# Moving the C product of one state slice per tile from GpSimd to VectorE, with the state carry-over adapted

A Trainium2 kernel in raw Bass, reviewed for correctness before it was run.

## The reference

~~~python
import numpy as np
import jax
import jax.numpy as jnp
def _softmax(x, axis=-1):
    return jax.nn.softmax(x, axis=axis)
def _gelu(x):
    return jax.nn.gelu(x, approximate=True)
def _silu(x):
    return jax.nn.silu(x)
def _sigmoid(x):
    return jax.nn.sigmoid(x)
def _layernorm(x, axis=-1, eps=1e-05):
    m = jnp.mean(x, axis=axis, keepdims=True)
    v = jnp.var(x, axis=axis, keepdims=True)
    return (x - m) / jnp.sqrt(v + eps)
def _scatter_add(tgt, idx, src, axis=0):
    return tgt.at[idx].add(src)
def _segment_sum(src, seg, n):
    return jax.ops.segment_sum(src, seg, n)
kernel_name = 'mk_macaron_d1_jaxref_r2_d80416'
def setup_inputs(seed: int=0):
    np.random.seed(seed)
    _w = jnp.asarray
    def _L0_attn_setup():
        import jax, jax.numpy as jnp
        import numpy as np
        BSZ, T, D, N, R = (2, 1024, 1024, 16, 128)
        key = jax.random.key(seed)
        ks = jax.random.split(key, 5)
        x = jax.random.normal(ks[0], (BSZ, T, D), dtype=jnp.float32)
        W_xproj = jax.random.normal(ks[1], (R + 2 * N, D), dtype=jnp.float32) * 0.02
        W_dt = jax.random.normal(ks[2], (D, R), dtype=jnp.float32) * 0.02
        b_dt = jnp.exp(jax.random.uniform(ks[3], (D,), minval=np.log(0.001), maxval=np.log(0.1)).astype(jnp.float32))
        A_log = jax.random.normal(ks[4], (D, N), dtype=jnp.float32) * 0.01
        D_param = jnp.ones((D,), dtype=jnp.float32)
        return {'x': x, 'W_xproj': W_xproj, 'W_dt': W_dt, 'b_dt': b_dt, 'A_log': A_log, 'D_param': D_param}
    _L0_attn_in = _L0_attn_setup()
    def _L0_ffn_setup():
        import jax, jax.numpy as jnp
        import numpy as np
        TOPK = 4
        key = jax.random.key(seed)
        k_x, k_a, k_b, k_w, k_bias = jax.random.split(key, 5)
        b, s, h, j, a, r = (4, 1024, 1024, 1024, 64, 16)
        x = jax.random.normal(k_x, (b, s, h), dtype=jnp.float32)
        A = jax.random.normal(k_a, (a, r, h), dtype=jnp.float32) * 0.02
        B = jax.random.normal(k_b, (a, j, r), dtype=jnp.float32) * 0.02
        W = jax.random.normal(k_w, (j, h), dtype=jnp.float32) * 0.02
        bias = jax.random.normal(k_bias, (j,), dtype=jnp.float32) * 0.02
        return {'x': x, 'A': A, 'B': B, 'W': W, 'bias': bias}
    _L0_ffn_in = _L0_ffn_setup()
    _d = {'L0_attn_x': _L0_attn_in['x'], 'L0_attn_W_xproj': _L0_attn_in['W_xproj'], 'L0_attn_W_dt': _L0_attn_in['W_dt'], 'L0_attn_b_dt': _L0_attn_in['b_dt'], 'L0_attn_A_log': _L0_attn_in['A_log'], 'L0_attn_D_param': _L0_attn_in['D_param'], 'L0_ffn_A': _L0_ffn_in['A'], 'L0_ffn_B': _L0_ffn_in['B'], 'L0_ffn_W': _L0_ffn_in['W'], 'L0_ffn_bias': _L0_ffn_in['bias']}
    _x0 = _d['L0_attn_x']
    _d['L0_attn_x'] = jax.random.normal(jax.random.fold_in(jax.random.key(seed), 1), (2, 2048, 1024), dtype=_x0.dtype)
    del _x0
    return _d
def reference(L0_attn_x, L0_attn_W_xproj, L0_attn_W_dt, L0_attn_b_dt, L0_attn_A_log, L0_attn_D_param, L0_ffn_A, L0_ffn_B, L0_ffn_W, L0_ffn_bias):
    def _L0_attn_ref(x, W_xproj, W_dt, b_dt, A_log, D_param):
        import jax, jax.numpy as jnp
        import numpy as np
        BSZ, T, D, N, R = (2, 1024, 1024, 16, 128)
        r = W_dt.shape[1]
        n = A_log.shape[1]
        xz = jnp.einsum('btd,rd->btr', x, W_xproj)
        delta_r = xz[..., :r]
        B_mat = xz[..., r:r + n]
        C_mat = xz[..., r + n:]
        delta = jax.nn.softplus(jnp.einsum('btr,dr->btd', delta_r, W_dt) + b_dt)
        A = -jnp.exp(A_log)
        dA = jnp.exp(delta[..., None] * A)
        Bu = delta[..., None] * B_mat[:, :, None, :] * x[..., None]
        def step(h, inp):
            dA_t, Bu_t, C_t = inp
            h = dA_t * h + Bu_t
            y = jnp.sum(h * C_t[:, None, :], axis=-1)
            return (h, y)
        h0 = jnp.zeros((x.shape[0], x.shape[2], n), dtype=Bu.dtype)
        _, ys = jax.lax.scan(step, h0, (dA.swapaxes(0, 1), Bu.swapaxes(0, 1), C_mat.swapaxes(0, 1)))
        y = ys.swapaxes(0, 1)
        return y + x * D_param
    def _L0_ffn_ref(x, A, B, W, bias):
        import jax, jax.numpy as jnp
        import numpy as np
        TOPK = 4
        vecs = jnp.einsum('arh,bsh->bsar', A, x)
        arrows = jnp.linalg.norm(vecs, axis=-1)
        _, idx = jax.lax.top_k(arrows, TOPK)
        routes = jax.nn.one_hot(idx, arrows.shape[-1], dtype=x.dtype).sum(-2) / TOPK
        v = jnp.einsum('bsa,bsar->bsr', routes, vecs)
        delta = jnp.einsum('bsa,ajr,bsr->bsj', routes, B, v)
        base = jnp.einsum('bsh,jh->bsj', x, W) + bias
        return base + delta
    x = L0_attn_x
    x = x + 0.5 * _L0_ffn_ref(_layernorm(x, axis=-1), L0_ffn_A, L0_ffn_B, L0_ffn_W, L0_ffn_bias)
    x = x + _L0_attn_ref(_layernorm(x, axis=-1), L0_attn_W_xproj, L0_attn_W_dt, L0_attn_b_dt, L0_attn_A_log, L0_attn_D_param)
    x = x + 0.5 * _L0_ffn_ref(_layernorm(x, axis=-1), L0_ffn_A, L0_ffn_B, L0_ffn_W, L0_ffn_bias)
    return x
_drawn_inputs = setup_inputs
def setup_inputs(seed=0):
    import zlib
    import numpy as np
    out = dict(_drawn_inputs(seed))
    spreads = {'L0_attn_D_param': (1.0, 0.2)}
    factors = {'L0_attn_b_dt': 5.578, 'L0_attn_A_log': 8.0, 'L0_ffn_A': 3.11, 'L0_ffn_bias': 3.66}
    for name, (base, spread) in spreads.items():
        noise = np.random.default_rng([zlib.crc32(name.encode()), seed]).standard_normal(out[name].shape)
        drawn = base * np.exp(spread * noise) if base else spread * noise
        out[name] = jnp.asarray(drawn.astype(out[name].dtype))
    for name, factor in factors.items():
        out[name] = (out[name] * factor).astype(out[name].dtype)
    return out
~~~

## The kernel before

This version passed the check below.

Parts that the change does not touch are left out, as marked.

~~~python
import concourse.bass as bass
from concourse import mybir
from contextlib import ExitStack
P = 128
TOPK = 4
EPS = 1e-5
X_SCALE = 1024.0
V_SCALE = 2.0 ** -21
NH = 4
NPR = 3
NXT = 3
AHEAD = 10
LEAD = 14
MIX_END = 48
SCAN0 = 3
SCAN1 = 60
SIZES = ((2, 2, 4, 4, 4), (4, 4, 4, 2, 2))
class Unit:
    def __init__(self, u, kind, n):
        self.u, self.kind, self.p, self.h = u, kind, u % 2, u // 2
        self.w = n if kind == 1 else None
        self.v = n if kind == 2 else None
        self.slots = []
        self.block0, self.block1 = 0, 0
        self.sums = [[] for _ in range(18)]
        self.zs = {}
        self.after = None
        self.f1s, self.f2s, self.z_end = 0, 0, 0
class Chunk:
    def __init__(self, q, fresh, rows, tiles, row0, tile0):
        self.q, self.fresh, self.rows = q, fresh, rows
        self.width = rows * P
        self.parts = 4 // rows
        self.row0, self.row1 = row0, row0 + rows
        self.tile0, self.tile1 = tile0, tile0 + tiles
        self.group0, self.group1 = 4 * self.tile0, 4 * self.tile1
def chunks(KD):
    out, row, tile = [], 0, 0
    for sizes in SIZES:
        for n, rows in enumerate(sizes):
            c = Chunk(len(out), n == 0, rows, KD * rows // 4, row, tile)
            out.append(c)
            row, tile = c.row1, c.tile1
    return out
def plan(NF, CH):
    NGRP = CH[-1].group1
    NSL = NGRP + 3
    chunk_of_row = [c for c in CH for _ in range(c.rows)]
    first_tile = {c.tile0: c for c in CH}
    slot_unit, first = {}, 0
    for u in range(SCAN0, SCAN1):
        last = (u + 1 - SCAN0) * NGRP // (SCAN1 - SCAN0)
        for n in range(first, last):
            slot_unit[n] = (u, n - first)
        first = last
    for n in range(3):
        slot_unit[NGRP + n] = (SCAN1, n)
    us, w, v = [], 0, 0
    for u in range(2 * NF):
        mixed = (u - LEAD + 1) * (NF - LEAD) // (MIX_END - LEAD) + LEAD
        ready = v < NF and slot_unit[chunk_of_row[v].group1 + 2][0] <= u - 2
        if w < NF and (u < LEAD or w < mixed or not ready):
            us.append(Unit(u, 1, w)); w += 1
        else:
            assert ready, u
            us.append(Unit(u, 2, v)); v += 1
    for a in us[SCAN0:SCAN1]:
        a.block0 = (a.u - SCAN0) * 4 * NGRP // (SCAN1 - SCAN0)
        a.block1 = (a.u + 1 - SCAN0) * 4 * NGRP // (SCAN1 - SCAN0)
    us[SCAN1].block0, us[SCAN1].block1 = 4 * NGRP, 4 * NSL
    f1_at = [a.u for a in us if a.kind == 1]
    for n in range(NSL):
        us[slot_unit[n][0]].slots.append(n)
    for G in range(NGRP):
        due = 4 * G + 10
        a = next(a for a in us[SCAN0:] if due < a.block1)
        third = (due - a.block0) * 18 // (a.block1 - a.block0) - 1
        a.sums[11 if third in (12, 13) else max(third, 0)].append(G)
    NTL = CH[-1].tile1
    prev = (0, 0)
    for t in range(NTL):
        ready_at = f1_at[first_tile[t].row1 - 1] + 2 if t in first_tile else 0
        late_u, late_i = slot_unit[max(4 * t - AHEAD, 0)]
        at = (max(prev[0] + 1, ready_at), 0)
# ... lines 85 to 89 left out
        elif t > 2:
            u, i = slot_unit[4 * t - 6]
            assert at <= ((u, 0) if i == 0 else (u, 1) if i < 3 else (u + 1, 0)), (t, at)
        us[at[0]].zs[at[1]] = t
        prev = at
# ... lines 95 to 102 left out
def build(nc, x, AT, BT, WT, bias, WxT, WdtT, b_dt, A_log, D_par, out):
    f32, f16, bf16, i32 = mybir.dt.float32, mybir.dt.float16, mybir.dt.bfloat16, mybir.dt.int32
    ALU, ACT, AX = mybir.AluOpType, mybir.ActivationFunctionType, mybir.AxisListType
    RMAX = bass.bass_isa.ReduceOp.max
    BSZ, T, D = x.shape
    KD = D // P
    R16 = 16
    NE = AT.shape[1] // R16
    NS = 16
    NN = 4
    NJ = P // NN
    RX = WdtT.shape[0]
    NX = WxT.shape[1]
    NTOK = BSZ * T
    NF = NTOK // P
    CT = 4 * P
    HF = D // 2
    KB = KD // 2
    CH = chunks(KD)
    NGRP = CH[-1].group1
    NTL = CH[-1].tile1
# ... lines 124 to 128 left out
    x2_d = nc.dram_tensor("x2_scratch", (NTOK, D), f32, kind="Internal").ap()
    xnT_d = nc.dram_tensor("xnT_scratch", (NTOK, D), f32, kind="Internal").ap()
    yT_d = nc.dram_tensor("yT_scratch", (NTOK, D), f32, kind="Internal").ap()
    dr_d = nc.dram_tensor("delta_rank_scratch", (NTOK, P), f32, kind="Internal").ap()
    bc_d = nc.dram_tensor("bc_scratch", (2 * NS, NTOK), f32, kind="Internal").ap()
    bi_d = nc.dram_tensor("bias_scratch", (3, D), bf16, kind="Internal").ap()
    dd_d = nc.dram_tensor("delta_scratch", (NTL * 2 * P, CT), f32, kind="Internal").ap()
# ... lines 136 to 138 left out
    US = plan(NF, CH)
    ctx = ExitStack()
    with ctx:
        def sb(name, shape, dt=f32):
            return ctx.enter_context(nc.sbuf_tensor(name, shape, dt))
        def sem(name):
            return ctx.enter_context(nc.semaphore(name))
# ... lines 146 to 204 left out
        def pb(name, shape, dt=f32):
            return ctx.enter_context(nc.psum_tensor(name, shape, dt))
# ... lines 207 to 246 left out
        block = ctx.enter_context(nc.Block())
        def channels_at(t):
            c = chunk_of_tile[t]
            return (t - c.tile0) * c.parts
        def column(i, part):
            return 16 * (channels_at(i // 16) + part) + i % 16
        def by_part(slot, t):
            return xt[:, slot, :].rearrange("p (u k t) -> p k u t", k=chunk_of_tile[t].parts, t=P)
        def split(a, c):
            return a.rearrange("p (k t) -> p k t", t=c.width)
        def block_at(a, twentieths):
            return a.block0 + (twentieths * (a.block1 - a.block0) + 10) // 20
        @block.sync
        def _(sp):
# ... lines 261 to 284 left out
            def load_y(b, a):
                if b.kind == 2:
# ... lines 287 to 289 left out
                    src = yT_d[row:row + P, :].rearrange("p (k t) -> p k t", t=P)
                    sp.dma_start(auxy, src).then_inc(s_ldy, 16)
            def load_x(b, a):
                sp.wait_ge(s_stx[b.p], b.h * 16)
                sp.wait_ge(s_xn2, a.f1s - (a.kind == 1))
                row = (b.w if b.kind == 1 else b.v) * P
                sp.dma_start(xin[:, b.p, :], (x_r if b.kind == 1 else x2_d)[row:row + P, :]).then_inc(s_ldx[b.p], 16)
            def pair_of(t, what, h):
                rows = dd_d[(2 * t + what) * P:(2 * t + what + 1) * P, :].rearrange("(j s) t -> j (s t)", s=4)
                return rows[:, 2 * h * CT:2 * (h + 1) * CT].unsqueeze(1).broadcast_to([NJ, NN, 2 * CT])
            def spread_delta(t, h):
                n = 2 * t + h
                sp.wait_ge(s_std, 32 * (t + 1))
                sp.wait_ge(s_dA, max(16 * (t - 1) - (2 if h else 0) + (16 if h else 0), 0) if n >= NPR else 0)
                dst = Dr[:, 2 * (n % NPR):2 * (n % NPR) + 2, :].rearrange("p s t -> p (s t)")
                sp.dma_start(dst, pair_of(t, 0, h)).then_inc(s_ldd[n % NPR], 16)
            def spread_inputs(t, h):
                n = 2 * t + h
                sp.wait_ge(s_std, 32 * (t + 1))
                sp.wait_ge(s_bm, (8 * (t - 1) if h == 0 else 8 * t - 1) if n >= NPR else 0)
                dst = Ur[:, 2 * (n % NPR):2 * (n % NPR) + 2, :].rearrange("p s t -> p (s t)")
                sp.dma_start(dst, pair_of(t, 1, h)).then_inc(s_ldu[n % NPR], 16)
            def spread_b(c, g):
                sp.wait_ge(s_stp, 32 * c.row1)
                sp.wait_ge(s_bm, 2 * (c.group0 - 4 + g + 1) if c.q else 0)
                src = bc_d[NN * g:NN * (g + 1), c.row0 * P:c.row1 * P].unsqueeze(0).broadcast_to([NJ, NN, c.width])
                sp.dma_start(Br[:, g, 0:c.width], src).then_inc(s_ldb[g], 16)
            def spread_c(c, g):
                sp.wait_ge(s_stp, 32 * c.row1)
                sp.wait_ge(s_cm, c.group0 - 4 + g + 1 if c.q else 0)
                src = bc_d[NS + NN * g:NS + NN * (g + 1), c.row0 * P:c.row1 * P]
                sp.dma_start(Cr[:, g, 0:c.width], src.unsqueeze(0).broadcast_to([NJ, NN, c.width])).then_inc(s_ldc[g], 16)
            def load_ranks(c):
                sp.wait_ge(s_stp, 32 * c.row1)
                sp.wait_ge(s_z, c.tile0)
                sp.dma_start(pieces(drT[:, 0:c.width]), dr_u[:, c.row0:c.row1, :]).then_inc(s_ldr, 16)
            def blocks_of(d, t):
                c, k = chunk_of_tile[t], channels_at(t)
# ... lines 328 to 330 left out
            def load_tile(t):
                sp.wait_ge(s_stn, 16 * chunk_of_tile[t].row1)
                sp.wait_ge(s_du, max(t - NXT + 2, 0))
                slot = t % (NXT - 1)
# ... lines 335 to 341 left out
            def turn(a, y_done):
                for part in range(2):
                    sp.wait_ge(s_u, a.u * 2 + 1 + part)
                    if part == 0:
                        sp.wait_ge(s_yT, 2 * y_done)
                    src = un2[:, part, :, :].rearrange("p k q -> p (k q)")
                    sp.dma_start_transpose(uT[:, part, :, :], src).then_inc(s_uc[part], 16)
            def loads(a, lo, hi):
                if a.u < SCAN0 or a.u > SCAN1:
# ... lines 351 to 373 left out
            def unit(l, a, b):
                late = l if l and l.kind == 1 else None
                ranks_due(a, 1)
                loads(a, 0, 2)
# ... lines 378 to 399 left out
                sp.wait_ge(s_res, a.u * 2 + 2)
                dst = (x2_d if a.kind == 1 else out_r)[(a.w if a.kind == 1 else a.v) * P:, :][0:P, :]
                sp.dma_start(dst, xin[:, a.p, :]).then_inc(s_stx[a.p], 16)
                loads(a, 18, 20)
                if b and 0 in b.zs:
# ... lines 405 to 409 left out
                        spread_delta(0, h)
            for l, a in zip([None] + US, US):
                unit(l, a, a.after)
            for n in range(2):
                sp.wait_ge(s_stx[n], 16 * NF)
        @block.gpsimd
        def _(pool):
            pool.memset(idf[:, :], 0.0).then_inc(s_idz, 1)
            pool.memset(idh[:, :], 0.0).then_inc(s_idz, 1)
            pool.wait_ge(s_idz, 2)
            for m in (idf, idh):
                pool.affine_select(out=m[:, :], in_=m[:, :], compare_op=ALU.not_equal, fill=1.0, base=0,
                                   pattern=[[-1, P]], channel_multiplier=1).then_inc(s_id, 1)
            pool.memset(onesb[:, :], 1.0).then_inc(s_id, 1)
            def largest(n):
                pool.wait_ge(s_amx, (1, 3, 2)[n])
                pool.partition_all_reduce(amr[:, n:n + 1], amm[:, n:n + 1], P, RMAX).then_inc(s_amr, 1)
            def low(w, k, src):
                return pool.tensor_tensor(w[:, 1, k, :], src, w[:, 0, k, :], ALU.subtract)
            def times_b(G):
                t, g = G // 4, G % 4
                c = chunk_of_tile[t]
                pool.wait_ge(s_e, max(G - NH + 1, 0))
                pool.wait_ge(s_ldb[g], 16 * (c.q + 1))
                b = Br[:, g, 0:c.width].unsqueeze(1)
                h = split(Hr[:, G % NH, :, :].rearrange("p s t -> p (s t)"), c)
                pair = [(2 * t + h) % NPR for h in range(2)]
                if g in (1, 2) and pair[0] < pair[1]:
                    u = split(Ur[:, 2 * pair[0]:2 * pair[0] + 4, :].rearrange("p s t -> p (s t)"), c)
                    pool.tensor_tensor(h, u, b.broadcast_to([P, 4 * c.parts, c.width]), ALU.mult).then_inc(s_bm, 2)
                    return
                for half in range(2):
                    pool.wait_ge(s_ldu[pair[half]], 16 * ((2 * t + half) // NPR + 1))
                    n = 2 * c.parts
                    u = split(Ur[:, 2 * pair[half]:2 * pair[half] + 2, :].rearrange("p s t -> p (s t)"), c)
                    pool.tensor_tensor(h[:, half * n:half * n + n, :], u, b.broadcast_to([P, n, c.width]),
                                       ALU.mult).then_inc(s_bm, 1)
            def times_c(G):
                g = G % 4
                c = chunk_of_tile[G // 4]
                pool.wait_ge(s_sv, G + 1)
                pool.wait_ge(s_ldc[g], 16 * (c.q + 1))
                h = split(Hr[:, G % NH, :, :].rearrange("p s t -> p (s t)"), c)
                by_c = Cr[:, g, 0:c.width].unsqueeze(1).broadcast_to([P, 4 * c.parts, c.width])
                pool.tensor_tensor(h, h, by_c, ALU.mult).then_inc(s_cm, 1)
            largest(0)
            for k in range(KD - NB5, KD):
                pool.wait_ge(s_scA, k + 1 - (KD - NB5))
                low(wA, k, stA[:, k, :]).then_inc(s_loAp, 1)
            largest(2)
            largest(1)
            for k in range(KB, KD):
                pool.wait_ge(s_scB, k + 1 - KB)
                low(wB, k, stB[:, k, :] if k < NB5 else stB2[:, k - NB5, :]).then_inc(s_loBp, 1)
            times_b(0)
            times_b(1)
            for G in range(NGRP):
                if G + 2 < NGRP:
                    times_b(G + 2)
                times_c(G)
        @block.tensor
        def _(pe):
            pe.wait_ge(s_id, 3)
            def blocks(dst, src, sem_done, idt):
                for k in range(KB):
                    last = nc.tensor.transpose(dst[:, k * P:(k + 1) * P], src(k), idt)
                last.then_inc(sem_done, 1)
            def product(dst, lhs, w, nb, third, first, stop):
                if third < 2:
                    for k in range(third * KB, (third + 1) * KB):
                        for wb in range(2):
                            last = nc.tensor.matmul(dst, lhs[:, 0, k, :], w[:, wb, k, nb * HF:(nb + 1) * HF],
                                                    start=(first and k == 0 and wb == 0), stop=False)
                else:
                    for k in range(KD):
                        last = nc.tensor.matmul(dst, lhs[:, 1, k, :], w[:, 0, k, nb * HF:(nb + 1) * HF],
                                                start=False, stop=(stop and k == KD - 1))
                return last
            def norm_blocks(b, half):
                if half == 0:
                    pe.wait_ge(s_xn, b.u + 1)
                if half == 0:
                    pe.wait_ge(s_u, b.u * 2)
                blocks(ptn[half], lambda k: xn[:, (half * KB + k) * P:(half * KB + k + 1) * P], s_xT, idf[:, :])
            def y_blocks(b, half):
                if half == 0:
                    pe.wait_ge(s_ldy, b.v * 16 + 16)
                else:
                    pe.wait_ge(s_u, b.u * 2)
                blocks(pty[half], lambda k: auxy[:, half * KB + k, :], s_yT, idf[:, :])
            def first_experts(b):
# ... lines 501 to 514 left out
                for nb in range(2):
                    for k in range(KD):
                        if k >= KD - NB5:
                            pe.wait_ge(s_loAp, k + 1 - (KD - NB5))
                        last = nc.tensor.matmul(pv[:, nb, :], xT[:, 0, k, :], wA[:, 1, k, nb * HF:(nb + 1) * HF],
                                                start=False, stop=(k == KD - 1))
                    last.then_inc(s_vec, 1)
            def first_base(a):
                pe.wait_ge(s_bsc, 1)
                for nb in range(2):
                    nc.tensor.matmul(po[:, nb, :], onesb[:, :], brow[:, nb * HF:(nb + 1) * HF], start=True, stop=False)
                for k in range(KD):
                    pe.wait_ge(s_hiW, k + 1)
                    for part in range(2):
                        for nb in range(2):
                            nc.tensor.matmul(po[:, nb, :], xT[:, part, k, :], wW[:, 0, k, nb * HF:(nb + 1) * HF],
                                             start=False, stop=False)
                for k in range(KD):
# ... lines 533 to 536 left out
            def experts(b, nb, third):
                if nb == 0 and third != 1:
                    pe.wait_ge(s_xhi, b.u * 2 + 2)
                    pe.wait_ge(s_xlo, b.u * 2 + (1 if third == 0 else 2))
                last = product(pv[:, nb, :], xT, wA, nb, third, True, True)
                if third == 2:
                    last.then_inc(s_vec, 1)
            def base(a, nb, third):
                if a.u == 0:
# ... lines 546 to 552 left out
            def first_routed(a):
# ... lines 554 to 561 left out
                for k in range(KD):
# ... lines 563 to 566 left out
                    for nb in range(2):
                        last = nc.tensor.matmul(po[:, nb, :], uT[:, 0, k, :], wB[:, 1, k, nb * HF:(nb + 1) * HF],
                                                start=False, stop=(k == KD - 1))
                        if k == KD - 1:
                            last.then_inc(s_out, 1)
            def routed(a, nb, third):
                if a.u == 0:
# ... lines 574 to 579 left out
                if third == 2:
                    last.then_inc(s_out, 1)
            def scan_blocks(l, half):
                if half == 0:
# ... lines 584 to 587 left out
            def scan_products(a, l, y):
# ... lines 589 to 595 left out
                for k in range(KD):
                    last = nc.tensor.matmul(pj[:, 0:NX], auxs3[:, k, :], wx[:, k, :], start=(k == 0), stop=(k == KD - 1))
                last.then_inc(s_pj, 1)
            def turn_products(l):
                pe.wait_ge(s_pk, l.w + 1)
                nc.tensor.transpose(pj[:, 2 * P:3 * P], pjs[:, 0:P], idf[:, :])
                nc.tensor.transpose(pj[0:NX - P, 3 * P:4 * P], pjs[:, P:NX], idf[:, :]).then_inc(s_pq, 1)
            def z(a, pos):
# ... lines 604 to 611 left out
                for n in range(c.parts):
                    last = nc.tensor.matmul(split(pz, c)[:, n, :], wdt[:, (k + n) * P:(k + n + 1) * P],
                                            drT[:, 0:c.width], start=True, stop=True)
                last.then_inc(s_z, 1)
            def states(a, third):
                for G in a.sums[third]:
                    sum_states(G)
            def sum_states(G):
# ... lines 620 to 625 left out
                for n in range(c.parts):
                    for s in range(4):
                        last = nc.tensor.matmul(split(py[32 * s:32 * s + 32, :], c)[:, n, :], Em[:, :], h[:, c.parts * s + n, :],
                                                start=(g == 0 and n == 0), stop=(g == 3 and n == c.parts - 1),
                                                tile_position=(0, 32 * s))
                last.then_inc(s_e, 1)
            def unit(l, a, b):
                late = l if l and l.kind == 1 else None
# ... lines 634 to 698 left out
        def _(act):
            act.preload_act_table_set("natural_log_exp_and_others")
            def weights_b(lo, hi):
                for k in range(lo, hi):
                    weight(wB, k, stB[:, k, :] if k < NB5 else stB2[:, k - NB5, :], 1, s_hiB, s_scB if k >= KB else None)
            def weight(w, k, src, col, s_hi, s_scaled=None):
                nc.scalar.activation(w[:, 0, k, :], src, ACT.Identity, scale=sc[:, col:col + 1]).then_inc(s_hi, 1)
                if s_scaled:
                    nc.scalar.activation(src, src, ACT.Identity, scale=sc[:, col:col + 1]).then_inc(s_scaled, 1)
            def refine(ln, scale_col):
                t = lnb[ln]
# ... lines 710 to 734 left out
            def high(b, half):
                act.wait_ge(s_xT, b.u * 2 + 1 + half)
                nc.scalar.activation(xT[:, 0, half * KB:(half + 1) * KB, :].rearrange("p k t -> p (k t)"), ptn[half],
                                     ACT.Copy).then_inc(s_xhi, 1)
            def squares(b, nb):
                act.wait_ge(s_vec, b.u * 2 + 1 + nb)
# ... lines 741 to 753 left out
            def scan_input_copies(l, half):
                act.wait_ge(s_nT, l.w * 2 + 1 + half)
                if half == 0:
                    act.wait_ge(s_stp, l.w * 32)
                nc.scalar.activation(auxs[:, half * HF:(half + 1) * HF], pt[:, :], ACT.Copy).then_inc(s_nc, 1)
            def projections(l):
                act.wait_ge(s_pj, l.w + 1)
                nc.scalar.activation(pjs, pj[:, 0:NX], ACT.Copy).then_inc(s_pk, 1)
            def projection_copies(l):
                act.wait_ge(s_pq, l.w + 1)
                act.wait_ge(s_stn, l.w * 16 + 16)
                nc.scalar.activation(drs, pj[:, 2 * P:3 * P], ACT.Copy)
                nc.scalar.activation(bcs[0:2 * NS, :], pj[0:2 * NS, 3 * P:4 * P], ACT.Copy)
                act.drain().then_inc(s_pc, 1)
            def magnitudes(a, pos):
                if pos not in a.zs:
                    return
                t = a.zs[pos]
                c, k = chunk_of_tile[t], channels_at(t)
                act.wait_ge(s_z, t + 1)
                act.wait_ge(s_std, 32 * t)
                for n in range(c.parts):
                    src, bias_k = split(pz, c)[:, n, :], bdt[:, k + n:k + n + 1]
                    nc.scalar.activation(split(dd[:, 0, :], c)[:, n, :], src, ACT.Abs, bias=bias_k)
                    nc.scalar.activation(split(dd[:, 1, :], c)[:, n, :], src, ACT.Relu, bias=bias_k)
            def softplus(a, pos):
                if pos not in a.zs:
                    return
                t = a.zs[pos]
                act.drain()
                nc.scalar.activation(dd[:, 0, :], dd[:, 0, :], ACT.Exp, scale=-1.0)
                act.drain()
                nc.scalar.activation(pz, dd[:, 0, :], ACT.Ln, bias=1.0).then_inc(s_l, 1)
            def delta_copy(a, pos):
                if pos in a.zs:
                    act.wait_ge(s_du, a.zs[pos] + 1)
                    nc.scalar.activation(dd[:, 0, :], pz, ACT.Copy).then_inc(s_dc, 1)
            def delta_out(a, pos):
                if pos not in a.zs:
                    return
                t = a.zs[pos]
                act.wait_ge(s_dc, t + 1)
                for n in range(2):
                    dst = dd_d[(2 * t + n) * P:(2 * t + n + 1) * P, :].rearrange("(i s) c -> s i c", s=4)
                    act.dma_start(dst, dd[:, n, :]).then_inc(s_std, 16)
            def keep_last(G):
                act.wait_ge(s_sc, 4 * G + 4)
                c, k, g = chunk_of_tile[G // 4], channels_at(G // 4), G % 4
                src = split(Hr[:, G % NH, :, :].rearrange("p s t -> p (s t)"), c)[:, :, c.width - 1]
                dst = hst[:, 16 * k:16 * (k + c.parts)].rearrange("p (k c) -> p k c", c=16)[:, :, 4 * g:4 * g + 4]
                nc.scalar.activation(dst, src.rearrange("p (s k) -> p k s", s=4), ACT.Copy).then_inc(s_sv, 1)
            def decay(i):
                if i % 4 == 1 and i > 4:
                    keep_last(i // 4 - 1)
                if i >= 4 * NGRP:
                    return
                n = i // 16 * 2 + i % 4 // 2
                act.wait_ge(s_ldd[n % NPR], 16 * (n // NPR + 1))
                act.wait_ge(s_sc, max(i - 1, 0))
                c = chunk_of_tile[i // 16]
                dst, src = split(pA[:, i % 2, :], c), split(Dr[:, 2 * (n % NPR) + i % 2, :], c)
                for part in range(c.parts):
                    m = column(i, part)
                    last = nc.scalar.activation(dst[:, part, :], src[:, part, :], ACT.Exp, scale=nA[:, m:m + 1])
                last.then_inc(s_dA, 1)
            def unit(l, a, b):
                late = l if l and l.kind == 1 else None
                def decays(lo, hi):
                    if SCAN0 <= a.u < SCAN1:
                        for i in range(block_at(a, lo - 2), block_at(a, hi - 2)):
                            decay(i + 2)
                if a.u == SCAN0:
                    act.wait_ge(s_set, 1)
                    decay(0)
                    decay(1)
                if a.u:
                    squares(a, 1)
                chosen(a)
                if a.u == 0:
                    weights_b(2, KD)
                if late:
                    scan_input_copies(late, 0)
                if late:
                    scan_input_copies(late, 1)
                decays(2, 4)
                magnitudes(a, 0)
                decays(4, 7)
                softplus(a, 0)
                decays(7, 8)
                if late:
                    projections(late)
                decays(8, 9)
                delta_copy(a, 0)
                if late:
                    projection_copies(late)
                decays(9, 10)
                delta_out(a, 0)
# ... lines 851 to 883 left out
            for k in range(KD):
                weight(wA, k, stA[:, k, :], 0, s_hiA, s_scA if k >= KD - NB5 else None)
            act.wait_ge(s_scl, 2)
            for k in range(KD):
# ... lines 888 to 896 left out
        def _(dve):
            V = nc.vector
# ... lines 899 to 907 left out
            dve.drain()
            def largest(n, piece, src, ld):
                dve.wait_ge(ld, 16)
                V.tensor_reduce(amx[:, 4 * n + piece:4 * n + piece + 1], src.rearrange("p k n -> p (k n)"), AX.X, ALU.max,
# ... lines 912 to 915 left out
            def power(n):
# ... lines 917 to 922 left out
                dve.drain()
                V.tensor_scalar(sc[:, 4 + n:5 + n], sc[:, 9:10], 2.0 ** 13, None, ALU.mult)
                dve.drain()
            def low(w, k, src, col, s_hi):
                dve.wait_ge(s_hi, k + 1)
                return V.scalar_tensor_tensor(w[:, 1, k, :], src, sc[:, col:col + 1], w[:, 0, k, :], ALU.mult, ALU.subtract)
            def stats(ln, src, s_done):
                t = lnb[ln]
                for n in range(2):
                    V.bn_stats(t["st"][:, 6 * n:6 * n + 6], src[:, n * HF:(n + 1) * HF])
                dve.drain()
                V.bn_aggr(t["mv"][:, :], t["st"][:, :]).then_inc(s_done, 1)
            def add_y(b, half):
                if half == 0:
                    dve.wait_ge(s_ldx[b.p], b.h * 16 + 16)
                dve.wait_ge(s_yT, b.v * 2 + 1 + half)
                dst = xin[:, b.p, half * HF:(half + 1) * HF]
                V.tensor_tensor(dst, pty[half], dst, ALU.add).then_inc(s_ya, 1)
            def unit_stats(b):
                if b.kind == 1:
                    dve.wait_ge(s_ldx[b.p], b.h * 16 + 16)
                else:
                    dve.drain()
                dve.wait_ge(s_xn, b.u)
# ... lines 947 to 952 left out
            def sums(a, nb):
                dve.wait_ge(s_sq, a.u * 2 + 1 + nb)
                V.tensor_reduce(n2[:, nb * NE // 2:(nb + 1) * NE // 2], sel3[:, nb * NE // 2:(nb + 1) * NE // 2, :],
                                AX.X, ALU.add)
            def choose(a):
                sums(a, 1)
# ... lines 959 to 965 left out
            def gather(a):
                mask_b = mask[:, :].unsqueeze(2).broadcast_to([P, NE, R16])
                dve.wait_ge(s_mk, a.u + 1)
                V.tensor_tensor(ranked, pv[:, :, :].rearrange("p b (a r) -> p r (b a)", r=R16),
                                mask[:, :].unsqueeze(1).broadcast_to([P, R16, NE]), ALU.mult).then_inc(s_gm, 1)
                dve.drain()
                V.tensor_reduce(pvs, ranked, AX.X, ALU.add)
                dve.drain()
                V.tensor_scalar(vh0[:, :], pvs, V_SCALE, None, ALU.mult)
                V.scalar_tensor_tensor(un[:, 0, :, :], mask_b, V_SCALE, pvs.unsqueeze(1).broadcast_to([P, NE, R16]),
                                       ALU.mult, ALU.mult).then_inc(s_u, 1)
                dve.drain()
                V.scalar_tensor_tensor(pvl, pvs, V_SCALE, vh0[:, :], ALU.mult, ALU.subtract)
                dve.drain()
                V.tensor_tensor(un[:, 1, :, :], mask_b, pvl.unsqueeze(1).broadcast_to([P, NE, R16]), ALU.mult).then_inc(s_u, 1)
            def result(a, nb):
                dve.wait_ge(s_out, a.u * 2 + 1 + nb)
                dst = xin[:, a.p, nb * HF:(nb + 1) * HF]
                V.scalar_tensor_tensor(dst, po[:, nb, :], sc[:, 3:4], dst, ALU.mult, ALU.add).then_inc(s_res, 1)
            def delta(a, pos):
                if pos not in a.zs:
                    return
                t = a.zs[pos]
                dve.wait_ge(s_l, t + 1)
                V.tensor_tensor(pz, pz, dd[:, 1, :], ALU.add)
                dve.drain()
                slot = t % (NXT - 1)
                dve.wait_ge(s_ldt[slot], 16 * (t // (NXT - 1) + 1))
                c = chunk_of_tile[t]
                by_rows = "p (k u t) -> p k u t"
                V.tensor_tensor(dd[:, 1, :].rearrange(by_rows, k=c.parts, t=P), pz.rearrange(by_rows, k=c.parts, t=P),
                                by_part(slot, t), ALU.mult).then_inc(s_du, 1)
            def scan(i):
                G, s = i // 4, i % 4
                c = chunk_of_tile[G // 4]
                if s == 0:
                    dve.wait_ge(s_bm, 2 * G + 2)
                    dve.wait_ge(s_sv, max(G - 15, 0))
                dve.wait_ge(s_dA, i + 1)
                for part in range(c.parts):
                    m = column(i, part)
                    h = split(Hr[:, G % NH, s, :], c)[:, part, :]
                    before = cst[:, 5:6] if c.fresh else hst[:, m:m + 1]
                    last = V.tensor_tensor_scan(h, split(pA[:, i % 2, :], c)[:, part, :], h, before, ALU.mult, ALU.add)
                last.then_inc(s_sc, 1)
            def sum_up(t):
                dve.wait_ge(s_e, 4 * t + 4)
                dve.wait_ge(s_ldv, 16 * (t + 1))
                c, k = chunk_of_tile[t], channels_at(t)
                for n in range(c.parts):
                    x_n = by_part(NXT - 1, t)[:, n, :, :]
                    y_n = split(py[:, :], c)[:, n, :].rearrange("p (u t) -> p u t", t=P)
                    last = V.scalar_tensor_tensor(x_n, x_n, Dp[:, k + n:k + n + 1], y_n, ALU.mult, ALU.add)
                last.then_inc(s_y, 1)
            def unit(l, a, b):
                def scans(lo, hi):
                    for i in range(block_at(a, lo), block_at(a, hi)):
                        if i % 16 == 8 and i >= 24:
                            sum_up(i // 16 - 1)
                        if i < 4 * NGRP:
                            scan(i)
                choose(a)
                scans(0, 2)
                gather(a)
                if a.u == 0:
                    for k in range(KB):
                        low(wB, k, stB[:, k, :], 1, s_hiB).then_inc(s_loB, 1)
                scans(2, 5)
                if b and b.kind == 2:
                    add_y(b, 0)
                if b and b.kind == 2:
                    add_y(b, 1)
                scans(5, 7)
                delta(a, 0)
                scans(7, 10)
                if b:
                    unit_stats(b)
                result(a, 0)
                scans(10, 14)
                if b:
                    low_part(b, 0)
                scans(14, 15)
                if b:
                    low_part(b, 1)
                delta(a, 1)
                scans(15, 18)
# ... lines 1052 to 1060 left out
            def combine():
                V.tensor_tensor(sc[:, 10:11], sc[:, 4:5], sc[:, 5:6], ALU.mult)
                dve.drain()
                V.tensor_scalar(sc[:, 10:11], sc[:, 10:11], 2.0 ** -7, None, ALU.mult)
                V.tensor_scalar(sc[:, 11:12], sc[:, 6:7], X_SCALE, None, ALU.mult)
                dve.drain()
                V.tensor_tensor(sc[:, 12:13], sc[:, 10:11], sc[:, 11:12], ALU.min)
                V.reciprocal(sc[:, 13:14], sc[:, 4:5])
                dve.drain()
                V.tensor_scalar(sc[:, 1:2], sc[:, 12:13], sc[:, 13:14], 2.0 ** 7, ALU.mult, ALU.mult)
                V.reciprocal(sc[:, 14:15], sc[:, 12:13])
                V.tensor_scalar(sc[:, 2:3], sc[:, 12:13], 1.0 / X_SCALE, None, ALU.mult).then_inc(s_scl, 1)
                dve.drain()
                V.tensor_scalar(sc[:, 3:4], sc[:, 14:15], 0.5, None, ALU.mult)
            def split_bias():
                dve.wait_ge(s_bld, 16)
# ... lines 1077 to 1107 left out
            dve.wait_ge(s_bmv, 16)
            V.tensor_scalar(brow[0:3, :], brow[0:3, :], sc[0:3, 12:13], None, ALU.mult).then_inc(s_bsc, 1)
            for k in range(KD):
                low(wW, k, stW[:, k, :], 2, s_hiW).then_inc(s_loW, 1)
# ... lines 1112 to 1119 left out
def kernel(L0_attn_x, L0_attn_W_xproj, L0_attn_W_dt, L0_attn_b_dt, L0_attn_A_log, L0_attn_D_param,
# ... lines 1121 to 1126 left out
    D = x.shape[2]
    A, B, W = np.asarray(L0_ffn_A), np.asarray(L0_ffn_B), np.asarray(L0_ffn_W)
# ... lines 1129 to 1142 left out
    args = [nc.dram_tensor(n, a.shape, mybir.dt.from_np(a.dtype), kind="ExternalInput").ap() for n, a in arrays.items()]
    out = nc.dram_tensor("out", x.shape, mybir.dt.float32, kind="ExternalOutput").ap()
# ... lines 1145 to 1148 left out
~~~

## The change

GpSimd carries both the input-by-B and the state-by-C products of the selective scan, so a little of that load moves to VectorE. For the first state of group `GV` in every tile, the scan writes its states over the decays in `pA`, and VectorE multiplies them by C into the `Hr` slice. GpSimd then multiplies only the other three states of that group. The last state needed by the next chunk is taken from `pA` by a new ScalarE copy, `keep_first`, because `Hr` holds the product by then.

~~~diff
--- before.py
+++ after.py
@@ -9,8 +9,9 @@
 NH = 4
 NPR = 3
 NXT = 3
 AHEAD = 10
+GV = 3
 LEAD = 14
 MIX_END = 48
 SCAN0 = 3
 SCAN1 = 60
@@ -448,10 +449,11 @@
                 g = G % 4
                 c = chunk_of_tile[G // 4]
                 pool.wait_ge(s_sv, G + 1)
                 pool.wait_ge(s_ldc[g], 16 * (c.q + 1))
-                h = split(Hr[:, G % NH, :, :].rearrange("p s t -> p (s t)"), c)
-                by_c = Cr[:, g, 0:c.width].unsqueeze(1).broadcast_to([P, 4 * c.parts, c.width])
+                first = c.parts if g == GV else 0
+                h = split(Hr[:, G % NH, :, :].rearrange("p s t -> p (s t)"), c)[:, first:, :]
+                by_c = Cr[:, g, 0:c.width].unsqueeze(1).broadcast_to([P, 4 * c.parts - first, c.width])
                 pool.tensor_tensor(h, h, by_c, ALU.mult).then_inc(s_cm, 1)
             largest(0)
             for k in range(KD - NB5, KD):
                 pool.wait_ge(s_scA, k + 1 - (KD - NB5))
@@ -798,14 +800,23 @@
                     act.dma_start(dst, dd[:, n, :]).then_inc(s_std, 16)
             def keep_last(G):
                 act.wait_ge(s_sc, 4 * G + 4)
                 c, k, g = chunk_of_tile[G // 4], channels_at(G // 4), G % 4
-                src = split(Hr[:, G % NH, :, :].rearrange("p s t -> p (s t)"), c)[:, :, c.width - 1]
-                dst = hst[:, 16 * k:16 * (k + c.parts)].rearrange("p (k c) -> p k c", c=16)[:, :, 4 * g:4 * g + 4]
-                nc.scalar.activation(dst, src.rearrange("p (s k) -> p k s", s=4), ACT.Copy).then_inc(s_sv, 1)
+                s0 = 1 if g == GV else 0
+                src = split(Hr[:, G % NH, s0:, :].rearrange("p s t -> p (s t)"), c)[:, :, c.width - 1]
+                dst = hst[:, 16 * k:16 * (k + c.parts)].rearrange("p (k c) -> p k c", c=16)[:, :, 4 * g + s0:4 * g + 4]
+                nc.scalar.activation(dst, src.rearrange("p (s k) -> p k s", s=4 - s0), ACT.Copy).then_inc(s_sv, 1)
+            def keep_first(i):
+                act.wait_ge(s_sc, i + 1)
+                c, k = chunk_of_tile[i // 16], channels_at(i // 16)
+                src = split(pA[:, i % 2, :], c)[:, :, c.width - 1]
+                dst = hst[:, 16 * k:16 * (k + c.parts)].rearrange("p (k c) -> p k c", c=16)[:, :, i % 16]
+                nc.scalar.activation(dst, src, ACT.Copy)
             def decay(i):
                 if i % 4 == 1 and i > 4:
                     keep_last(i // 4 - 1)
+                if i % 16 == 4 * GV + 2 and i < 4 * NGRP:
+                    keep_first(i - 2)
                 if i >= 4 * NGRP:
                     return
                 n = i // 16 * 2 + i % 4 // 2
                 act.wait_ge(s_ldd[n % NPR], 16 * (n // NPR + 1))
@@ -1004,10 +1015,16 @@
                 dve.wait_ge(s_dA, i + 1)
                 for part in range(c.parts):
                     m = column(i, part)
                     h = split(Hr[:, G % NH, s, :], c)[:, part, :]
+                    a = split(pA[:, i % 2, :], c)[:, part, :]
                     before = cst[:, 5:6] if c.fresh else hst[:, m:m + 1]
-                    last = V.tensor_tensor_scan(h, split(pA[:, i % 2, :], c)[:, part, :], h, before, ALU.mult, ALU.add)
+                    last = V.tensor_tensor_scan(a if i % 16 == 4 * GV else h, a, h, before, ALU.mult, ALU.add)
+                if i % 16 == 4 * GV:
+                    dve.drain()
+                    dve.wait_ge(s_ldc[GV], 16 * (c.q + 1))
+                    by_c = Cr[:, GV, 0:c.width].unsqueeze(1).broadcast_to([P, c.parts, c.width])
+                    last = V.tensor_tensor(split(Hr[:, G % NH, s, :], c), split(pA[:, i % 2, :], c), by_c, ALU.mult)
                 last.then_inc(s_sc, 1)
             def sum_up(t):
                 dve.wait_ge(s_e, 4 * t + 4)
                 dve.wait_ge(s_ldv, 16 * (t + 1))
~~~

## The check

The check is the build for the chip, then a run in the instruction-level simulator with its race detector on. The run must end, and the outputs must be finite and agree with the reference within bounds. The ways it can end:

A. it passes
B. a data race: two accesses to the same memory (SBUF, PSUM or DRAM) that nothing orders, a PSUM bank conflict among them
C. a semaphore race: a wait that different increments can meet, or an increment or clear that is not ordered with a wait and can change what the wait sees
D. deadlock or hang: instructions wait on each other for ever, whether the build finds the cycle, the simulator stops, or the run times out
E. NaN or inf turns up in an output or on the way
F. wrong values: finite, but they differ from the reference by more than the check allows
G. a read of memory that was never written or still holds another tile's data, or an access out of bounds
H. the build refuses the kernel: no space, an operand or instruction that the hardware rules do not allow, or a check of the builder such as low-precision accumulation
I. the chip stops the program with an error

## The review, before the run

The affected steps are `i % 16 == 12`, where `g = 3` and `s = 0`. `pA`'s declaration is not shown. It is taken to be two fp32 PSUM banks, since 512 fp32 is 2 KiB.

**`pA` reuse, the largest new hazard.** The half `i % 2` now carries decays, then states, then the next decays.
- `scan(i)` waits `s_dA >= i + 1`. It scans in place, drains, multiplies, and only the product carries `last.then_inc(s_sc, 1)`. That is still one increment per step.
- `keep_first(i)` runs inside `decay(i + 2)`, before that step's Exp, and waits `s_sc >= i + 1`. This is the value `decay(i + 2)` already waited for (`max(i - 1, 0)`), so ScalarE gains no stricter wait.
- ScalarE then reads and overwrites the same half in program order. The passing version does this in `weight`, which reads `src` and then rewrites it without a drain.
- `decay(i + 1)` works in the other half. VectorE next touches this half in `scan(i + 2)`, which needs `s_dA >= i + 3`. No two engines share the bank at once.

**`Hr` slice 0 of slot 3.** `times_b` writes it, the scan reads it, and VectorE overwrites it after `dve.drain()`. PE's wait in `sum_states` is not shown; if it is on `s_cm`, the product is ordered through `s_sc`, `keep_last`'s wait for `4 * G + 4`, `s_sv`, `times_c` and `s_cm`. The old code already relied on the `s_sc` to `s_sv` part of that chain. Refilling waits on `s_e` as before.

**State carry in `hst`.** `keep_first` writes column `16 * (k + part) + 12`, which is `column(i, part)`. `keep_last` writes 13 to 15 for that group, so nothing is lost or written twice. Only `keep_last` increments `s_sv`, still once per group. `keep_first` precedes it on ScalarE, and `decay` likewise lets a last instruction signal for earlier ones. The shortest distance between uses of a channel is four tiles, or 16 groups, so `G - 15` covers the carry. Outside fresh chunks, the column's last reader is `scan(i)` itself.

**`Cr[:, 3]`, now with a second reader.** The reload waits for `s_cm >= c.group0`. This follows `times_c(group0 - 1)`, hence that group's `keep_last`, hence VectorE's last product of the old chunk. VectorE waits `16 * (c.q + 1)`, as GpSimd does, and the next DMA cannot start before that read. No foreign increment can meet the wait.

**Deadlock, the least trusted place.** VectorE now needs the C load at scan `4 * group0 + 12`. GpSimd needed it only after scan `4 * group0 + 15`. The body of `loads` that places `spread_c(c, 3)` is not shown.
- At that scan VectorE has waited for `times_b(group0 + 3)`, which GpSimd runs after `times_c(group0)`. So `s_cm >= group0` already holds.
- Nearby waits on the sync queue do not need this scan. `spread_delta(t + 1, 1)` needs decay `16 * t + 13`, which needs only scan `16 * t + 11`. `spread_inputs(t + 1, 1)` needs `times_b(4 * t + 3)`.
- A cycle needs the load queued behind a unit-level wait, such as `s_res`, that lies past this scan. The buffer frees several steps earlier, so that placement is unlikely.

**Shapes.** `split` orders slices as `s * parts + part`, so `[:, first:, :]` with `first = c.parts` drops exactly `s = 0`. The broadcast count `4 * c.parts - first` agrees. `keep_last` has `3 * parts` sources for `[parts, 3]` destinations. `keep_first` is `[P, parts]` on both sides.

**Operands.** Scan and product each take one tensor from `pA` and one from SBUF, so the one-PSUM-input rule in the Trainium skill's "PSUM — Partial Sum Buffer" holds. With fp32, the PSUM output is legal too. In-place scanning was already used, over the other operand.

**Ends of loops.** The last `keep_first` runs at `4 * NGRP - 2`, inside its guard, and takes step `4 * NGRP - 4`, which is 12 modulo 16.

**Numerics.** The arithmetic and precision are unchanged if `pA` is fp32. No new unwritten read appears.

Chances: A 77%, B 5%, C 1%, D 8%, E 1%, F 4%, G 1%, H 2%, I 1%.

Forecast: A.

## The result

The version failed with a data race.

~~~text
RaceCondition: Single-core race (core 0)
WRITE(pA) without proper synchronization with prior op READ(pA) which is Activation instruction #207, but this WRITE is only synchronized with Activation instructions through #202.
Prior Instruction I-18505 : ACT Activation wait:S[s_sc]>=13 out=[dt.float32@hst_set+12:[[128, 128], [16, 2]]] in=[dt.float32@pA_set+255:[[1024, 128], [256, 2]], 0, 1, 0] func=ActivationFunctionType.Copy 
Current Instruction I-18508 : ACT Activation wait:S[s_sc]>=13 out=[dt.float32@pA_set:[[1024, 128], [1, 256]]] in=[dt.float32@mreg_set+9216:[[21504, 128], [1, 256]], 0, dt.float32@nA_set+14:[[128, 128], [1, 1]], 0] func=ActivationFunctionType.Exp 
~~~

## The repair

A later version passed the same check. Against the failing version:

~~~diff
--- before.py
+++ after.py
@@ -805,18 +805,19 @@
                 src = split(Hr[:, G % NH, s0:, :].rearrange("p s t -> p (s t)"), c)[:, :, c.width - 1]
                 dst = hst[:, 16 * k:16 * (k + c.parts)].rearrange("p (k c) -> p k c", c=16)[:, :, 4 * g + s0:4 * g + 4]
                 nc.scalar.activation(dst, src.rearrange("p (s k) -> p k s", s=4 - s0), ACT.Copy).then_inc(s_sv, 1)
             def keep_first(i):
                 act.wait_ge(s_sc, i + 1)
                 c, k = chunk_of_tile[i // 16], channels_at(i // 16)
                 src = split(pA[:, i % 2, :], c)[:, :, c.width - 1]
                 dst = hst[:, 16 * k:16 * (k + c.parts)].rearrange("p (k c) -> p k c", c=16)[:, :, i % 16]
                 nc.scalar.activation(dst, src, ACT.Copy)
+                act.drain()
             def decay(i):
                 if i % 4 == 1 and i > 4:
                     keep_last(i // 4 - 1)
                 if i % 16 == 4 * GV + 2 and i < 4 * NGRP:
                     keep_first(i - 2)
                 if i >= 4 * NGRP:
                     return
                 n = i // 16 * 2 + i % 4 // 2
                 act.wait_ge(s_ldd[n % NPR], 16 * (n // NPR + 1))
~~~

## Why

**The fault.** `keep_first` makes ScalarE a reader of `pA`, and nothing but ScalarE's program order puts that read before ScalarE's own next write to the same half, which the race detector did not accept. The lines are `nc.scalar.activation(dst, src, ACT.Copy)`, with `src` taken from `pA[:, i % 2, :]`, and the Exp in `decay`, whose `dst` is `split(pA[:, i % 2, :], c)`.

**The trip in the message.** The prior instruction waits for `s_sc` at 13, writes `hst` at offset 12, and reads `pA` at offset 255 with step 256, count 2. That is `keep_first(12)` in the first tile: the wait is `i + 1`, the half is `12 % 2 = 0`, the width is 256 and there are two parts.

The current instruction uses `nA` column 14 and writes 256 elements of `pA` from offset 0. That is part 0 of `decay(14)`, since `column(14, 0)` is 14 and the half is again 0. The guard `i % 16 == 4 * GV + 2` holds at 14, so `keep_first(12)` is called just before that Exp. They overlap at element 255.

**Why the wait does not help.** `decay(14)` waits `max(i - 1, 0)`, which is 13, the same value `keep_first(12)` waited for. VectorE gave that increment when it finished step 12, before the copy could start, so it says nothing about the copy's end. What it does carry is VectorE's own `dve.wait_ge(s_dA, i + 1)`, met by the last Exp of `decay(12)`. That agrees with a message which does not grant ordering through #207.

The wait on `s_ldd` concerns a spread DMA and also carries nothing of the copy. `keep_first` has no increment, and no wait or drain that depends on it precedes the Exp. Before the change, the `pA` reader in the printed code was VectorE's scan, and `s_sc` ordered it.

**The repair.** The only changed line is `act.drain()` after the copy. The drain lets ScalarE finish the copy before the Exp is issued. It stands inside `keep_first`, so it covers every tile and every part. The later version passed the same check, so the rest of the change stands as written as far as that check sees: the VectorE product, the slices in `times_c`, the `s0` offsets in `keep_last`, and the second reader of `Cr`.

Within the program's ordering this is a real cure: the read is complete before the write starts. Whether it also prevents a wrong value that would otherwise occur is not shown.

**Not settled.** `weight` also reads `src` on ScalarE and then rewrites it with no drain, and that passed. There the reader and the writer walk `src` with the same access pattern. Here the reader picks one element per part and the writer streams all 256. This may be why the checker treats them differently, but no run isolates it, and the memory space may matter too.

It is also not shown whether an increment on the copy with a ScalarE wait on it would pass (not run), or what the values would have been without the drain.

## On a chip

Harm on a chip is not shown. The Trainium skill's "ScalarE: Activation LUTs" says back-to-back ACTIVATEs overlap by about 93 ns, so the Exp may start before the copy ends. By the code, though, the Exp reaches element 255 only as its last of 256 and the copy reads it first, so a wrong value looks unlikely, and no page measures a same-engine write after a read on ScalarE.

## The review in hindsight

The review found the exact pair of accesses and then closed it wrongly: "ScalarE then reads and overwrites the same half in program order. The passing version does this in `weight`, which reads `src` and then rewrites it without a drain."

It assumed that one passing precedent makes program order on ScalarE sufficient for this pair too. It did not compare the patterns. `weight` reads and rewrites the same elements in the same order; `keep_first` reads the last element of each part and the Exp streams over all of them.

The step before it held the clue: "This is the value `decay(i + 2)` already waited for". That was taken as meaning no stricter wait. It also means the Exp learns nothing about the copy, because `s_sc` at `i + 1` is reached before the copy starts. `softplus` shows the opposite practice, with `act.drain()` between its dependent ScalarE instructions, though there a read follows a write.

B got 5%, and the place named as least trusted was the C load, which the later pass cleared. The other closures held in that pass: increment counts, `hst` columns, slice shapes, and the second reader of `Cr`.

## What to carry to other kernels

When a change gives an engine a new read of a buffer that the same engine later overwrites, look for an order between those two instructions, not only between engines. A semaphore wait on the writer counts only if its increment comes after the new read has ended; a value the reader itself already waited for says nothing about the end of that read. Program order on one engine did not satisfy the race detector here, and one drain after the read did. Before leaning on a passing same-engine precedent, compare its access patterns and memory space with those of the new pair; why `weight` passed was not isolated here.
